# A change to a kernel

A Trainium2 kernel in raw Bass. Each change is traced through the code before it is run; then its result is given, and at the end why.

## The inputs

From the reference program:

~~~python
kernel_name = 'mk_gnn_preln_d4_gnn_r32_76f5c8'
~~~

The reference program's inputs, by name, type and shape:

~~~text
x: float32 [3125, 256]
src: int32 [53125]
dst: int32 [53125]
edge_attr_16: float32 [53125, 16]
node_vec1: float32 [3125, 1]
L0_gnn_W: float32 [256, 2]
L0_gnn_attn_l: float32 [2]
L0_gnn_attn_r: float32 [2]
L0_gnn_bias: float32 [2]
L1_gnn_weight: float32 [256, 256]
L1_gnn_bias: float32 [256]
L1_gnn_gamma: float32 [256]
L1_gnn_beta: float32 [256]
L1_gnn_running_mean: float32 [256]
L1_gnn_running_var: float32 [256]
L2_gnn_weight: float32 [256, 256]
L2_gnn_attn_l: float32 [4, 64]
L2_gnn_attn_r: float32 [4, 64]
L3_gnn_W_l: float32 [256, 256]
L3_gnn_b_l: float32 [256]
L3_gnn_W_r: float32 [256, 256]
L3_gnn_b_r: float32 [256]
L3_gnn_W_e: float32 [256, 16]
L3_gnn_att: float32 [4, 64]
L3_gnn_bias: float32 [256]
~~~

## The kernel

This version passes the check below. Parts that the changes do not touch are left out, as marked.

~~~python
from contextlib import ExitStack
import concourse.bass as bass
from concourse import mybir
F32 = mybir.dt.float32
BF16 = mybir.dt.bfloat16
I32 = mybir.dt.int32
ALU = mybir.AluOpType
ACT = mybir.ActivationFunctionType
X_AXIS = mybir.AxisListType.X
P = 128
NODES = 3125
EDGES = 53125
# ... lines 13 to 17 left out
NODE_TILES = -(-NODES // P)
LAST_ROWS = NODES - (NODE_TILES - 1) * P
EDGE_TILES = -(-EDGES // P)
ITEMS = EDGE_TILES + NODE_TILES - 1
# ... lines 22 to 43 left out
def tile_loop(eng, count, unroll, body, first=0):
    main = count // unroll
    with eng.Fori(0, main) as i:
        for u in range(unroll):
            body(i * unroll + (first + u), (first + u) % unroll, i + (first + u) // unroll)
    for t in range(first + main * unroll, first + count):
        body(t, t % unroll, t // unroll)
def build(nc, io, out):
# ... lines 52 to 55 left out
    def sem(name, kept=False):
        s = nc.alloc_semaphore(name=name)
        if not kept:
            stage_sems.append(s)
        return s
# ... lines 61 to 81 left out
    def hold(eng, who, s, value):
        eng.wait_ge(s, value)
        eng.sem_inc(idle[who], 1)
    with ctx:
        banks = ctx.enter_context(nc.psum_tensor("banks", [P, 8, 512], F32))
        bank = [banks[:, i, :] for i in range(8)]
# ... lines 88 to 192 left out
        with nc.Block() as block:
            @block.sync
            def _(sp):
                sp.dma_start(starts_i, io["tile_starts"].broadcast_to([NODE_TILES, EDGE_TILES])).then_inc(dst_loaded, 16)
# ... lines 197 to 211 left out
                sp.dma_start(tile_col[:], item_tile_d.unsqueeze(0).broadcast_to([P, ITEMS])).then_inc(tile_back, 16)
# ... lines 213 to 222 left out
            def _(pool):
                pool.iota(iota_i[:], [[1, P]], base=0, channel_multiplier=0).then_inc(consts_i, 1)
                pool.iota(pidx_i[:], [[0, 1]], base=0, channel_multiplier=1).then_inc(consts_i, 1)
                pool.iota(items_i[:], [[IPB, BLOCKS]], base=0, channel_multiplier=1).then_inc(consts_i, 1)
                pool.memset(ident[:], 0.0).then_inc(pool_chain_s, 1)
                pool.wait_ge(pool_chain_s, 1)
                pool.affine_select(out=ident[:], in_=ident[:], compare_op=ALU.not_equal, fill=1.0, base=0,
                                   pattern=[[-1, P]], channel_multiplier=1).then_inc(consts_i, 1)
                pool.wait_ge(group_ready, 1)
                for b in range(BLOCKS):
                    rows = bass.IndirectOffsetOnAxis(ap=group_i[:, b:b + 1], axis=0)
                    pool.indirect_dma_start(dst_ext_i[:, b, :], None, io["dst_ext"], rows).then_inc(lists_in[b], 16)
                    pool.indirect_dma_start(src_i[:, b, :], None, io["src_tiles"], rows).then_inc(lists_in[b], 16)
            @block.vector
            def _(dve):
# ... lines 238 to 254 left out
                last = NODE_TILES - 1
                c.link(dve.tensor_scalar(below[:, 0:last], bank[0][:, 0:last], -1.0, 0.0, ALU.add, ALU.max))
                c.link(dve.tensor_tensor(below[:, 0:last], below[:, 0:last], iota_t[:, 0:last], ALU.add))
                c.link(dve.tensor_tensor(passed[:, :, 0:last], items_f[:].unsqueeze(2).broadcast_to([IPB, BLOCKS, last]),
                                         below[0:IPB, 0:last].unsqueeze(1).broadcast_to([IPB, BLOCKS, last]), ALU.is_gt))
                c.link(dve.tensor_reduce(tile_of[:], passed[:, :, 0:last], X_AXIS, ALU.add))
# ... lines 261 to 263 left out
                c.mark(dve.tensor_tensor(tile_onehot[:], tile_of[:].unsqueeze(2).broadcast_to([IPB, BLOCKS, NODE_TILES]),
                                         iota_t[0:IPB, :].unsqueeze(1).broadcast_to([IPB, BLOCKS, NODE_TILES]), ALU.is_equal))
# ... lines 266 to 273 left out
                c.link(dve.tensor_tensor(loc, cur, base_of[:].unsqueeze(2).broadcast_to([IPB, BLOCKS, P]), ALU.subtract))
# ... lines 275 to 300 left out
            def _(pe):
# ... lines 302 to 305 left out
                for n, rows in enumerate((loc, on, lasts[:], src_f, hi_f)):
                    for b in range(BLOCKS):
                        ins = pe.transpose(bank[1 + n][:, b * IPB:(b + 1) * IPB], rows[:, b, :], ident[0:IPB, 0:IPB])
# ... lines 309 to 326 left out
        def pipelined(eng, steps):
            for i in range(NODE_TILES + max(lag for lag, _ in steps)):
                for lag, fn in steps:
                    if 0 <= i - lag < NODE_TILES:
                        t = i - lag
                        fn(t, t % 2, t // 2)
        LAG_SCALE, LAG_COLS, LAG_OUT = 2, 4, 6
# ... lines 334 to 347 left out
        def norm_tiles(dve, s, updates, copy_cols, finish, later=()):
            n = len(updates)
            def stats(t, slot, rnd):
                if updates:
                    updated, base = updates[-1][1]
                    dve.wait_ge(updated, t + base + 1)
                dve.bn_stats(stat[:, slot, :],
                             x[:, t, :]).then_inc(s.stats_ready, 1)
            def variance(t, slot, rnd):
# ... lines 357 to 360 left out
            def scale(t, slot, rnd):
                dve.wait_ge(s.std_ready, t + 1)
                dve.reciprocal(column(rstd, t), column(small[2], t)).then_inc(s.rstd_ready, 1)
            def minus_mean(t, slot, rnd):
# ... lines 365 to 369 left out
            pipelined(dve, steps[:1] + ([(n + LAG_OUT, from_products(dve, s, finish))] if finish else []) + steps[1:] + [
                (n, stats), (n + LAG_SCALE, scale)] + (
                [(n + LAG_COLS, to_columns(dve, s, copy_cols))] if copy_cols else []) + [
                (n + LAG_SCALE, minus_mean), (n, variance)] + list(later))
        def norm_rows(act, s, keep=None, later=()):
            def root(t, slot, rnd):
                act.wait_ge(s.var_ready, t + 1)
                act.activation(column(small[2], t), moments[:, slot, 1:2], ACT.Sqrt, bias=eps_col[:]).then_inc(s.std_ready, 1)
            def rows(t, slot, rnd):
                tile_x = x[:, t, :]
                kw = dict(bias=column(shift, t), scale=column(rstd, t))
# ... lines 381 to 385 left out
            pipelined(act, [(0, root), (LAG_SCALE, rows)] + list(later))
        def project(pe, s, groups, keep=None):
            def turn(t, slot, rnd):
# ... lines 389 to 391 left out
                for k in range(CHUNKS):
                    rows = h_ring[:, slot, :] if keep is None else keep[:, t, :]
                    ins = pe.transpose(bank[slot][:, k * P:(k + 1) * P], rows[:, k * P:(k + 1) * P], ident[:])
# ... lines 395 to 403 left out
            pipelined(pe, [(0, turn), (1, multiply)])
# ... lines 405 to 412 left out
        class Segments:
            def __init__(self, name):
                self.rows = sem(f"seg_rows_{name}")
# ... lines 416 to 421 left out
        def segment_max_pe(pe, s, values, heads, ready):
            pe.wait_ge(ready, 1)
            for hd in range(heads):
                for b in range(BLOCKS):
                    ins = pe.transpose(bank[hd][0:IPB, b * P:(b + 1) * P], values[:, b * IPB:(b + 1) * IPB, hd], ident[:])
                ins.then_inc(s.rows, 1)
# ... lines 428 to 447 left out
        def segment_max_dve(dve, c, s, result, heads):
# ... lines 449 to 460 left out
            dve.wait_ge(s.rows, heads)
# ... lines 462 to 517 left out
        with nc.Block() as block:
            @block.sync
            def _(sp):
                sp.dma_start(wbuf[:, :, 0:2], io["l0_w"]).then_inc(l0_loads, 16)
                sp.dma_start(attn[:], io["l0_attn"].broadcast_to([P, 6])).then_inc(l0_loads, 16)
                sp.dma_start(gate[:], io["gate"]).then_inc(l0_loads, 16)
                sp.wait_ge(terms_made, 1)
                sp.dma_start(node_terms_d.unsqueeze(0), node_terms.rearrange("p k n -> p (k n)")).then_inc(a5_out, 16)
# ... lines 526 to 563 left out
            def _(dve):
# ... lines 565 to 571 left out
                def keep_z(t, slot, rnd):
                    dve.tensor_copy(z[:, bass.ds(t, 1), :].rearrange("p a k -> p (a k)"), bank[2 + slot][:, 0:2]
# ... lines 574 to 588 left out
        CHUNK = 4
        CHUNK_EDGES = CHUNK * P
        EDGE_CHUNKS = ITEMS // CHUNK
        VALS = 2 * NODE_TILES
# ... lines 593 to 595 left out
        place_ring = sb("place_ring", [P, 2, 2, CHUNK_EDGES], BF16)
        picked = flat(acc[:])[:, 200:600].rearrange("p (s u v n) -> p s u v n", s=2, u=CHUNK, v=2)
        er_parts = flat(acc[:])[:, 800:800 + 3 * ITEMS // 2].bitcast(BF16).rearrange("p (w k) -> p w k", k=3)
        er_rest = spare[:, 0:2 * ITEMS].rearrange("p (k w) -> p k w", k=2)
        er_picked = spare[:, 2048:2048 + 3 * ITEMS].rearrange("p (w k) -> p w k", k=3)
        er_edges = spare[:, 3584:3584 + ITEMS]
        er_turned = spare[0:NODE_TILES, 1024:1024 + P]
        tiles_turned = spare[0:NODE_TILES, 1280:1280 + ITEMS]
        er_items = bank[7][:, 0:ITEMS]
        edge_vals = maxima
        er_turned_ready = sem("er_turned_ready")
        er_rows_ready = sem("er_rows_ready")
        er_items_ready = sem("er_items_ready")
        er_split = sem("er_split")
        rows_in = [sem(f"rows_in{u}") for u in range(ROW_SLOTS)]
        place_ready = sem("place_ready")
# ... lines 612 to 617 stand in the diff
        MASKS = EDGE_CHUNKS // SPLITS
        off_tile = flat(g_ring)[:, 0:400].rearrange("p (s k u n) -> p s k u n", s=2, k=2, u=CHUNK)
        tile_mask = flat(g_ring)[:, 400:400 + MASKS * CHUNK * NODE_TILES].rearrange("p (s u n) -> p s u n", s=MASKS, u=CHUNK)
        distances = sem("distances")
        with nc.Block() as block:
            @block.scalar
            def _(act):
                def mask(t, slot):
                    if not (isinstance(t, int) and t < MASKS):
                        act.wait_ge(picks_done, t - (MASKS - 1))
# ... lines 628 to 636 stand in the diff
                    if not (isinstance(t, int) and t < 2):
                        hold(pool, "pool", masks_done, t - 1)
                    pool.tensor_tensor(off_tile[:, slot, 0, :, :],
                                       hi_col[:, bass.ds(t * CHUNK, CHUNK)].unsqueeze(2).broadcast_to([P, CHUNK, NODE_TILES]),
                                       iota_t[:].unsqueeze(1).broadcast_to([P, CHUNK, NODE_TILES]), ALU.subtract
                                       ).then_inc(distances, 1)
                    pool.wait_ge(distances, t * 2 + 1)
                    pool.tensor_tensor(off_tile[:, slot, 1, :, :], off_tile[:, slot, 0, :, :], off_tile[:, slot, 0, :, :], ALU.mult
                                       ).then_inc(distances, 1)
                distance(0, 0)
                distance(1, 1)
                tile_loop(pool, EDGE_CHUNKS - 2, MASKS, lambda t, u, rnd: distance(t, u % 2), first=2)
            @block.sync
            def _(sp):
                def load(t, slot, rnd):
                    if not (isinstance(t, int) and t < ROW_SLOTS):
                        sp.wait_ge(place_ready, t - (ROW_SLOTS - 1))
                    for k, d in enumerate((src_rows_d, dst_rows_d)):
                        sp.dma_start(edge_rows[:, slot, k, :],
                                     d[bass.ds(t * CHUNK_EDGES, CHUNK_EDGES)].unsqueeze(0).broadcast_to([P, CHUNK_EDGES])
                                     ).then_inc(rows_in[slot], 16)
                for t in range(ROW_SLOTS):
                    load(t, t, 0)
                tile_loop(sp, EDGE_CHUNKS - ROW_SLOTS, ROW_SLOTS, load, first=ROW_SLOTS)
            @block.tensor
            def _(pe):
                pe.transpose(bank[6][0:NODE_TILES, 0:P], node_vals[:, 2, :], ident[:])
                for b in range(BLOCKS):
                    ins = pe.transpose(bank[4][0:NODE_TILES, b * IPB:(b + 1) * IPB], tile_onehot[:, b, :], ident[0:IPB, 0:IPB])
                ins.then_inc(er_turned_ready, 1)
                pe.wait_ge(er_rows_ready, 1)
                pe.matmul(er_items, er_turned, tiles_turned, start=True, stop=True).then_inc(er_items_ready, 1)
                pe.wait_ge(er_split, 1)
                def pick(t, slot, rnd):
# ... lines 671 to 676 stand in the diff
                            pe.matmul(bank[slot][:, u * VALS:(u + 1) * VALS], place_ring[:, slot, 0, e],
                                      node_parts[:, part, :], start=(part == 0), stop=(part == 2))
                        ins = pe.matmul(bank[slot][:, CHUNK * VALS + u * 3:CHUNK * VALS + u * 3 + 3], place_ring[:, slot, 1, e],
                                        er_parts[:, bass.ds(t * CHUNK + u, 1), :].rearrange("p a k -> p (a k)"), start=True, stop=True)
                    ins.then_inc(vals_ready, 1)
                pick(0, 0, 0)
                pick(1, 1, 0)
                tile_loop(pe, EDGE_CHUNKS - 2, 2, pick, first=2)
            @block.vector
            def _(dve):
                c = Chain(dve, "stage3_dve")
                dve.wait_ge(er_turned_ready, 1)
                c.mark(dve.tensor_copy(er_turned, bank[6][0:NODE_TILES, 0:P]))
                c.link(dve.tensor_copy(tiles_turned, bank[4][0:NODE_TILES, 0:ITEMS]))
                dve.sem_inc(er_rows_ready, 1)
                dve.wait_ge(er_items_ready, 1)
                c.link(dve.tensor_copy(er_parts[:, :, 0], er_items))
                c.link(dve.tensor_tensor(er_rest[:, 0, :], er_items, er_parts[:, :, 0], ALU.subtract))
                c.link(dve.tensor_copy(er_parts[:, :, 1], er_rest[:, 0, :]))
                c.link(dve.tensor_tensor(er_rest[:, 1, :], er_rest[:, 0, :], er_parts[:, :, 1], ALU.subtract))
                c.link(dve.tensor_copy(er_parts[:, :, 2], er_rest[:, 1, :]))
                dve.sem_inc(er_split, 1)
                def places(t, slot, row_slot, rnd):
                    dve.wait_ge(rows_in[row_slot], rnd * 32 + 32)
                    if not (isinstance(t, int) and t < 2):
                        dve.wait_ge(vals_ready, t - 1)
                    dve.tensor_scalar(place_ring[:, slot, :, :].rearrange("p k e -> p (k e)"),
                                      edge_rows[:, row_slot, :, :].rearrange("p k e -> p (k e)"),
                                      p_index[:], None, ALU.is_equal).then_inc(place_ready, 1)
                def pick(t, mask_slot):
                    slot = mask_slot % 2
                    dve.wait_ge(vals_ready, t + 1)
                    dve.wait_ge(masks_done, t + 1)
# ... lines 710 to 718 stand in the diff
                                      ).then_inc(reduced, 1)
                def three(t, u, rnd):
                    places(t, u % 2, u % ROW_SLOTS, rnd * (MASKS // ROW_SLOTS) + u // ROW_SLOTS)
                    pick(t - 1, (u - 1) % MASKS)
                    add(t - 2, u % 2)
                places(0, 0, 0, 0)
                places(1, 1, 1, 0)
                pick(0, 0)
                three(2, 2, 0)
                three(3, 3, 0)
                tile_loop(dve, EDGE_CHUNKS - 4, MASKS, three, first=4)
                pick(EDGE_CHUNKS - 1, (EDGE_CHUNKS - 1) % MASKS)
                for t in (EDGE_CHUNKS - 2, EDGE_CHUNKS - 1):
                    add(t, t % 2)
# ... lines 733 to 747 left out
        with nc.Block() as block:
# ... lines 749 to 763 left out
            def _(dve):
# ... lines 765 to 768 left out
                c.link(dve.tensor_tensor(er_edges, er_picked[:, :, 0], er_picked[:, :, 1], ALU.add))
                c.link(dve.tensor_tensor(er_edges, er_edges, er_picked[:, :, 2], ALU.add))
# ... lines 771 to 795 left out
        near_b = place_ring[:].rearrange("p a b e -> p (a b e)").rearrange("p (s u n) -> p s u n", s=2, n=P)
# ... lines 797 to 805 left out
        with nc.Block() as block:
            @block.vector
            def _(dve):
                c = Chain(dve, "stage5_dve")
                for t in range(0, SUM_GROUPS, 2):
                    if t >= 4:
                        dve.wait_ge(sums_ready0, t - 3)
                    dve.tensor_tensor(onehot_b[:, t // 2 % 2, :, :],
                                      iota_b[:].unsqueeze(1).broadcast_to([P, GROUP, P]),
                                      dst_col[:, t * GROUP:(t + 1) * GROUP].unsqueeze(2).broadcast_to([P, GROUP, P]),
# ... lines 816 to 857 left out
            def _(act):
                def keep(k):
                    act.wait_ge(sums_ready0, (k + 1) * SPAN)
                    act.copy(sums_by_part[:, k * SPAN * GROUP:(k + 1) * SPAN * GROUP, :, :].rearrange("p a k v -> p (a k v)"),
                             bank[4 + k % 2][:, 0:SPAN * GROUP * 12]).then_inc(sums_free0, 1)
                for t in range(1, SUM_GROUPS, 2):
# ... lines 864 to 866 left out
                    for half in range(2):
                        act.wait_ge(near_made, 2 * n + half + 1)
                        act.activation(near_b[:, n % 2, half * 4:half * 4 + 4, :].rearrange("p u n -> p (u n)"), bank[n % 2 * 2 + half][:, :],
                                       ACT.Relu, bias=ones[:, 0:1], scale=-1.0).then_inc(odd_ready, 1)
# ... lines 871 to 896 left out
        with nc.Block() as block:
            @block.sync
            def _(sp):
                sp.dma_start(wbuf[:, :, 0:FEAT], io["l1_w"]).then_inc(l1_loads, 16)
                sp.dma_start(norm1[:], io["l1_norm"]).then_inc(l1_loads, 16)
                def store(t, slot, rnd):
                    sp.wait_ge(s1.out_free, t + 3)
                    sp.dma_start(gcn_table[bass.ds(t * P, P), :],
                                 h[:, bass.ds(t, 1), :].rearrange("p a f -> p (a f)")).then_inc(gcn_stored, 16)
                tile_loop(sp, NODE_TILES, 5, store)
# ... lines 907 to 922 left out
            def _(act):
# ... lines 924 to 928 left out
                def scale(t, slot, rnd):
                    act.activation(h[:, t, :], bank[2 + slot][:, 0:FEAT], ACT.Identity, scale=column(dinv, t)).then_inc(s1.out_free, 1)
                norm_rows(act, s1, later=[(LAG_SCALE + 2, from_products(act, s1, scale))])
            @block.vector
            def _(dve):
# ... lines 934 to 958 left out
                def add_gated(t, slot, rnd):
                    tile_x = x[:, bass.ds(t, 1), :].rearrange("p a f -> p (a f)")
                    dve.scalar_tensor_tensor(out=tile_x, in0=h[:, bass.ds(t, 1), :].rearrange("p a f -> p (a f)"),
                                             scalar=gate_out[:, bass.ds(t, 1)], in1=tile_x,
# ... lines 963 to 1007 left out
        def item_tiles(eng, t0, n, table=None, top=NODE_TILES - 1):
            _, tiles = nc.values_load_multi_w_load_instructions((table or item_tile)[0:1, bass.ds(t0, n)], engines=(eng.engine,),
# ... lines 1010 to 1012 left out
        with nc.Block() as block:
            @block.gpsimd
            def _(pool):
                for e in range(EDGE_TILES):
                    if e >= RING:
                        pool.wait_ge(summed1, e - RING + 1)
                    pool.indirect_dma_start(edge_ring[:, e % ROWS_KEPT, 0:FEAT], None, gcn_table,
                                            bass.IndirectOffsetOnAxis(ap=edge_src[:, e:e + 1], axis=0)).then_inc(rows1_in[e % RING], 16)
            @block.sync
            def _(sp):
                sp.dma_start(edge_of, edge_tile_d.unsqueeze(0)).then_inc(edge_of_in, 16)
                for dst, name in ((wbuf[:, :, 0:FEAT], "l2_w"), (wt2, "l2_wt"), (attn2[:], "l2_attn")):
                    sp.dma_start(dst, io[name]).then_inc(l2_loads, 16)
                sp.dma_start(row_b[:], io["l1_bias"].broadcast_to([P, FEAT])).then_inc(l2_loads, 16)
                def store_places(c):
                    sp.wait_ge(placed1, c + 1)
                    sp.dma_start(places_d[c, :, :], place_ring[:, c % 2, 0, :]).then_inc(places_out[c % 2], 16)
                for c in range(EDGE_CHUNKS):
                    slot = c % 2
                    if c >= 2:
                        sp.wait_ge(summed1, (c - 1) * CHUNK)
                    if c < EDGE_TILES // CHUNK:
                        at = c * CHUNK % ROWS_KEPT
                        sp.dma_start(edge_ring[:, at:at + CHUNK, FEAT:GCN_COLS],
                                     io["edge_attr"][c * CHUNK:(c + 1) * CHUNK, :].rearrange("u (e f) -> e u f", e=P)
# ... lines 1038 to 1041 left out
                    sp.wait_ge(onehot1, (c + 1) * CHUNK)
                    sp.dma_start(onehots_d[c, :, :], onehot[:, slot * CHUNK:(slot + 1) * CHUNK, :].rearrange("p u n -> p (u n)")
# ... lines 1044 to 1046 left out
                store_places(EDGE_CHUNKS - 1)
                for u in range(2):
                    sp.wait_ge(onehots_out[u], 16 * EDGE_CHUNKS // 2)
                    sp.wait_ge(places_out[u], 16 * EDGE_CHUNKS // 2)
            @block.scalar
            def _(act):
                def load_attrs(k):
                    act.dma_start(attr_in[:, k % 2, :], io["attr_t"][:, k * SPLIT:(k + 1) * SPLIT]).then_inc(attr_loaded[k % 2], 16)
                def part(k, n):
                    if n == 0:
                        act.wait_ge(attr_loaded[k % 2], 16 * (k // 2 + 1))
                        if k >= 2:
                            act.wait_ge(parts_out[k % 2], 48 * (k // 2))
                        act.copy(attr_parts[:, k % 2, 0, :], attr_in[:, k % 2, :]).then_inc(part_ready, 1)
                    else:
                        act.wait_ge(rest_made, 2 * k + n)
                        act.copy(attr_parts[:, k % 2, n, :], attr_rest[:, k % 2, n - 1, :]).then_inc(part_ready, 1)
                    lo, hi = n * 3, min(n * 3 + 3, PAIRS)
                    act.wait_ge(part_ready, 3 * k + n + 1)
                    act.dma_start(attr_parts_d[lo:hi, :, k * SPLIT:(k + 1) * SPLIT].rearrange("b p c -> p b c"),
                                  attr_parts[:, k % 2, n:n + 1, :].broadcast_to([P, hi - lo, SPLIT])).then_inc(parts_out[k % 2], 16)
                act.copy(acc[:, :, 0:FEAT], h[:]).then_inc(own_rows_in, 1)
                def place(c):
# ... lines 1070 to 1072 left out
                    act.activation(place_ring[:, c % 2, 0, :], bank[4 + c % 2][:, :], ACT.Relu, bias=ones[:, 0:1], scale=-1.0).then_inc(placed1, 1)
                load_attrs(0)
                load_attrs(1)
                for c in range(EDGE_CHUNKS):
                    for k in range(SPLITS):
                        for n, at in enumerate((0, 16, 26)):
                            if (k * SPLIT_STEP + at) // CHUNK == c:
                                part(k, n)
# ... lines 1081 to 1086 left out
            def _(pe):
                def fold():
# ... lines 1089 to 1101 left out
                for t in range(ITEMS):
# ... lines 1103 to 1105 left out
                    if t == FOLD_AT:
                        fold()
                    if t % CHUNK == 2:
                        far(t // CHUNK)
                    if u % CHUNK == 0 and t < EDGE_TILES:
                        pe.wait_ge(attrs_landed[u // CHUNK], 16 * (t // RING + 1))
# ... lines 1112 to 1116 left out
                    pe.matmul(bank[u % ACC_BANKS][:, 0:GCN_COLS], onehot[:, u, :],
                              edge_ring[:, bass.ds(slots_at[t % G], 1), :].rearrange("p a f -> p (a f)"), start=True, stop=True
                              ).then_inc(summed1, 1)
            @block.vector
            def _(dve):
                c = Chain(dve, "stage7_dve")
                def make_onehot(t):
                    if t >= RING:
                        dve.wait_ge(summed1, t - RING + 1)
                        dve.wait_ge(onehots_out[t // CHUNK % 2], 16 * (t // RING))
                    dve.tensor_scalar(onehot[:, t % RING, :], iota_b[:], dst_col[:, t:t + 1], None, ALU.is_equal).then_inc(onehot1, 1)
                def rest(k, n):
# ... lines 1129 to 1151 left out
                for t in range(ITEMS):
# ... lines 1153 to 1156 left out
                    into = acc[:, bass.ds(tiles[t % 4], 1), 0:GCN_COLS].rearrange("p a f -> p (a f)")
# ... lines 1158 to 1167 left out
                    if k < SPLITS and at == 12:
                        rest(k, 0)
                    if k < SPLITS and at == 22:
                        rest(k, 1)
# ... lines 1172 to 1178 left out
        with nc.Block() as block:
            @block.sync
            def _(sp):
                def store(t, slot, rnd):
                    sp.wait_ge(s2.out_free, t + 3)
                    sp.dma_start(l2_table[bass.ds(t * P, P), :], row_ring[:, slot, :]).then_inc(rows_out[slot], 16)
                    sp.dma_start(logit_table[bass.ds(t * P, P), :], row_ring[:, slot, FEAT:L2_COLS]).then_inc(rows_out[slot], 16)
                tile_loop(sp, NODE_TILES, 2, store)
# ... lines 1187 to 1189 left out
            def _(act):
                def keep(t, slot, rnd):
                    if t >= 2:
                        act.wait_ge(rows_out[slot], rnd * 32)
                    act.copy(row_ring[:, slot, :], bank[2 + slot][:, 0:L2_COLS]).then_inc(s2.out_free, 1)
                turned_copy = to_columns(act, s2, lambda slot: act.copy(flat(ht_ring[:, slot, :, :]), bank[slot][:, 0:FEAT]))
                norm_rows(act, s2, later=[(LAG_SCALE + 1, turned_copy), (LAG_SCALE + 2, from_products(act, s2, keep))])
# ... lines 1197 to 1200 left out
            def _(dve):
                c = Chain(dve, "stage8_dve")
                def scale(t, slot, rnd):
                    rows = acc[:, bass.ds(t, 1), 0:FEAT].rearrange("p a f -> p (a f)")
                    dve.scalar_tensor_tensor(out=rows, in0=rows, scalar=dinv[:, bass.ds(t, 1)], in1=row_b[:],
                                             op0=ALU.mult, op1=ALU.add).then_inc(scaled_in, 1)
                def add(t, slot, rnd):
                    rows = acc[:, bass.ds(t, 1), 0:FEAT].rearrange("p a f -> p (a f)")
                    tile_x = x[:, bass.ds(t, 1), :].rearrange("p a f -> p (a f)")
                    dve.wait_ge(scaled_in, t + 1)
                    dve.scalar_tensor_tensor(out=tile_x, in0=rows, scalar=0.0, in1=tile_x,
                                             op0=ALU.max, op1=ALU.add).then_inc(x2_done, 1)
                norm_tiles(dve, s2, [(scale, (scaled_in, 0)), (add, (x2_done, 0))], None, None)
                c.link(dve.tensor_tensor(loop_attr[:], acc[:, :, FEAT:GCN_COLS],
                                         small[0][:].unsqueeze(2).broadcast_to([P, NODE_TILES, EDGE_DIM]), ALU.mult))
# ... lines 1216 to 1287 left out
        with nc.Block() as block:
            @block.sync
            def _(sp):
# ... lines 1291 to 1299 left out
                sp.dma_start(row_b[:], io["l3_att"].broadcast_to([P, FEAT])).then_inc(l3_loads, 16)
                sp.dma_start(edge_tile, edge_tile_d.unsqueeze(0)).then_inc(edge_tile_in, 16)
                with nc.allow_non_contiguous_dma(reason="small tables, once"):
                    sp.dma_start(mins, masks_d.rearrange("i k e -> i (k e)")[:, 3 * P - 1:3 * P + 1].unsqueeze(0).broadcast_to([HEADS, ITEMS, 2])
                                 ).then_inc(consts_in, 16)
                    sp.dma_start(first_loc[:], dst_rows_d.rearrange("(g x) -> x g", x=G * P)[0:1, :].broadcast_to([P, GROUPS])
                                 ).then_inc(consts_in, 16)
                    sp.dma_start(first_reset, masks_d.rearrange("(g i) k e -> (i k e) g", i=G)[0:1, :].broadcast_to([P, GROUPS])
# ... lines 1308 to 1329 left out
            def _(pool):
                pool.iota(head_pattern, [[1, HEADS], [0, G]], base=0, channel_multiplier=0).then_inc(patterns_drawn, 1)
                pool.iota(item_pattern, [[0, HEADS], [1, G]], base=0, channel_multiplier=0).then_inc(patterns_drawn, 1)
                pool.wait_ge(idx2_in, 32)
                for k in range(GROUPS2):
                    for t in range(k * G2, (k + 1) * G2):
                        pool.indirect_dma_start(side_logits[:, t, :], None, logit_table,
                                                bass.IndirectOffsetOnAxis(ap=idx2[:, 0, t:t + 1], axis=0)).then_inc(sides_in[k], 16)
                    for t in range(k * G2, (k + 1) * G2):
                        pool.indirect_dma_start(acc[:, t, 0:L2_COLS], None, l2_table,
                                                bass.IndirectOffsetOnAxis(ap=idx2[:, 1, t:t + 1], axis=0)).then_inc(rows2_in[k], 16)
            @block.tensor
            def _(pe):
# ... lines 1343 to 1369 left out
                def multiply(t, slot, rnd):
# ... lines 1371 to 1376 left out
                    left, right = bank[2 + slot * 2][:, 0:L3_COLS], bank[3 + slot * 2][:, 0:L3_COLS]
# ... lines 1378 to 1380 left out
                    for k in range(CHUNKS):
                        pe.matmul(left, ht_ring[:, slot, k, :], wbuf[:, k, 0:L3_COLS], start=(k == 0), stop=False)
                    pe.matmul(left, ones_b, bias_rows[:, 0:L3_COLS], start=False, stop=True).then_inc(s3.projected, 1)
                pipelined(pe, [(0, turn), (1, multiply)])
            @block.scalar
            def _(act):
# ... lines 1387 to 1390 left out
                def next_exps(t, slot, rnd):
                    if t % G2 == G2 - 1 and t + 1 < NODE_TILES:
                        exps((t + 1) // G2)
                def root(t, slot, rnd):
                    act.wait_ge(s3.var_ready, t + 1)
                    act.activation(column(small[2], t), moments[:, slot, 1:2], ACT.Sqrt, bias=eps_col[:]).then_inc(s3.std_ready, 1)
                def rows(t, slot, rnd):
                    act.wait_ge(s3.norm_ready, t + 1)
                    if t >= 2:
                        act.wait_ge(s3.turned, t - 1)
                        act.wait_ge(base3, t - 1)
                    act.activation(h_ring[:, slot, :], x[:, t, :], ACT.Relu, bias=column(shift, t), scale=column(rstd, t)
                                   ).then_inc(s3.rows_ready, 1)
                def left(t, slot, rnd):
                    act.wait_ge(s3.projected, t + 1)
                    act.copy(h[:, t, :], bank[2 + slot * 2][:, 0:FEAT])
                    act.copy(xl_linear[:, t, :], bank[2 + slot * 2][:, FEAT:L3_COLS]).then_inc(left_ready, 1)
                def part(k):
                    def copy(t, slot, rnd):
                        act.wait_ge((s3.projected, rest_ready)[k], t + 1)
                        act.copy(xr_parts[:, t, k, :], (bank[3 + slot * 2][:, 0:L3_COLS], rest_ring[:, slot, :])[k]).then_inc(parts_made[k], 1)
# ... lines 1412 to 1419 stand in the diff
                c.link(dve.memset(heads_of[:], 0.0))
                dve.wait_ge(l3_loads, 16 * 12)
                half = P // 2
                for f in range(CHUNKS):
                    for n in range(2):
                        c.mark(dve.tensor_copy(heads_of[n * half:(n + 1) * half, f, 2 * f + n:2 * f + n + 1],
                                               attt[n * half:(n + 1) * half, f:f + 1]))
                dve.wait_ge(c.sem, c.n)
                dve.sem_inc(heads3_ready, 1)
                c.mark(dve.tensor_scalar(row_b[:], row_b[:], 1.0 - NEG_GAT, None, ALU.mult))
                dve.wait_ge(folded3, 1)
                for n in range(2):
                    at = n * CHUNKS * HEADS
                    c.mark(dve.tensor_scalar(wbuf[:, :, n * L3_COLS + FEAT:(n + 1) * L3_COLS],
                                             bank[6][:, at:at + CHUNKS * HEADS].rearrange("p (k n) -> p k n", k=CHUNKS),
# ... lines 1435 to 1470 left out
                def group_logits(k):
# ... lines 1472 to 1478 left out
                    dve.tensor_tensor(weights, weights, small[0][:, ts].unsqueeze(2).broadcast_to([P, G2, HEADS]), ALU.subtract
                                      ).then_inc(less2, 1)
                def group_shares(k):
# ... lines 1482 to 1486 left out
                    c.link(dve.tensor_tensor(weights, weights, small[1][:, ts].unsqueeze(2).broadcast_to([P, G2, HEADS]), ALU.mult))
                def softmax(t, slot, rnd):
# ... lines 1489 to 1494 left out
                def weigh(t, slot, rnd):
                    dve.tensor_tensor(head_rows_of(t), head_rows_of(t), alpha[:, t, :].unsqueeze(2).broadcast_to([P, HEADS, HEAD_DIM]), ALU.mult
                                      ).then_inc(tile_weighed, 1)
                def fold(t, slot, rnd):
                    rows = head_rows_of(t)
                    dve.wait_ge(tile_weighed, t + 1)
                    dve.tensor_tensor(rows[:, 0:2, :], rows[:, 0:2, :], rows[:, 2:4, :], ALU.add).then_inc(tile_folded, 1)
                def mean(t, slot, rnd):
                    rows = head_rows_of(t)
# ... lines 1504 to 1506 left out
                    dve.tensor_tensor(mean_head[:, slot, :], rows[:, 0, :], rows[:, 1, :], ALU.add).then_inc(tile_meaned, 1)
                def add_mean(t, slot, rnd):
                    tile_x = x[:, t, :].rearrange("p (h d) -> p h d", h=HEADS)
                    dve.wait_ge(tile_meaned, t + 1)
                    dve.tensor_tensor(tile_x, tile_x, mean_head[:, slot, :].unsqueeze(1).broadcast_to([P, HEADS, HEAD_DIM]), ALU.add
                                      ).then_inc(x3_done, 1)
                def stats(t, slot, rnd):
# ... lines 1514 to 1517 left out
                def variance(t, slot, rnd):
# ... lines 1519 to 1522 left out
                def scale(t, slot, rnd):
                    dve.wait_ge(s3.std_ready, t + 1)
                    dve.reciprocal(column(rstd, t), column(small[2], t)).then_inc(s3.rstd_ready, 1)
                def minus_mean(t, slot, rnd):
                    dve.wait_ge(s3.rstd_ready, t + 1)
                    dve.scalar_tensor_tensor(out=column(shift, t), in0=moments[:, slot, 0:1], scalar=-1.0, in1=column(rstd, t),
                                             op0=ALU.mult, op1=ALU.mult).then_inc(s3.norm_ready, 1)
                def base(t, slot, rnd):
                    dve.wait_ge(s3.rows_ready, t + 1)
                    dve.tensor_tensor(x[:, t, :], x[:, t, :], h_ring[:, slot, :], ALU.add).then_inc(base3, 1)
                def rest(t, slot, rnd):
                    dve.wait_ge(parts_made[0], t + 1)
                    if t >= 2:
                        dve.wait_ge(last_ready, t - 1)
                        dve.wait_ge(parts_made[1], t - 1)
                    dve.tensor_tensor(rest_ring[:, slot, :], bank[3 + slot * 2][:, 0:L3_COLS], xr_parts[:, t, 0, :], ALU.subtract
                                      ).then_inc(rest_ready, 1)
                def last(t, slot, rnd):
                    dve.wait_ge(parts_made[1], t + 1)
# ... lines 1542 to 1550 stand in the diff
                c.mark(dve.scalar_tensor_tensor(out=first_place, in0=first_reset, scalar=0.0, in1=first_place,
                                                op0=ALU.is_equal, op1=ALU.mult))
                c.link(dve.tensor_copy(att_cols.rearrange("p (h d) -> p h d", h=HEADS)[:, :, 0:HEAD_DIM],
                                       row_b[:].rearrange("p (h d) -> p h d", h=HEADS)))
        free_sems(middle_sems)
        late_sems = clear_sems()
        own_logits = sb("own_logits", [P, NODE_TILES, HEADS])
        PAIR_STEPS = ITEMS // 2
        QUADS = ITEMS // 4
        GQ = G // 4
        GP = G // 2
        OWN_PAIRS = (NODE_TILES + 1) // 2
        OWN_FIRST = 8
        slots = arena[:, :].rearrange("p (s f) -> p s f", s=SLOTS)
# ... lines 1565 to 1570 left out
        own_attr_last = place_ring[:].rearrange("p a b e -> p (a b e)").bitcast(F32)[0:EDGE_DIM, 0:512].rearrange("p (s e) -> p s e", s=2)
# ... lines 1572 to 1579 left out
        attrs_turned = place_ring[:, :, 1, :].rearrange("p s (u e) -> p s u e", u=4)
# ... lines 1581 to 1631 left out
        def own_at(s, offset):
            first, rest = divmod(s - offset, 2)
            if rest == 0 and 0 <= first < OWN_FIRST:
                return [first]
            o, rest = divmod(s - offset - PAIR_STEPS, 2)
            return [o + OWN_FIRST] if rest == 0 and 0 <= o < OWN_PAIRS - OWN_FIRST else []
# ... lines 1638 to 1647 left out
        def groups_at(s, offset):
            g, rest = divmod(s - offset, GP)
            return [g] if rest == 0 and 0 <= g < GROUPS else []
        def quads_at(s, offset):
            q, rest = divmod(s - offset, 2)
            return [q] if rest == 0 and 0 <= q < QUADS else []
        with nc.Block() as block:
            @block.gpsimd
            def _(pool):
                for t in range(ITEMS):
# ... lines 1658 to 1666 left out
                    pool.indirect_dma_start(slots[:, t % SLOTS, :], None, l3_table,
                                            bass.IndirectOffsetOnAxis(ap=src_idx[:, t:t + 1], axis=0)
                                            ).then_inc(rows3_in[t % (SLOTS // 2)], 16)
            @block.sync
            def _(sp):
                tiles = {}
                def load_attrs(t):
# ... lines 1674 to 1677 left out
                    sp.dma_start(attrs_turned[:, t // 4 % 2, t % 4, :],
                                 pair_rows[:, bass.ds(tiles[t // 4][t % 4], 1), :].rearrange("k a e -> k (a e)")
                                 ).then_inc(attrs3_in[t % 8], 16)
                def load_places(q):
                    if q >= 2:
                        sp.wait_ge(summed3, 2 * q - 2)
                    sp.dma_start(place_ring[:, q % 2, 0, :], places_d[q, :, :]).then_inc(places3_in[q % 2], 16)
# ... lines 1685 to 1717 left out
            def _(pe):
                tiles = {}
                def sums(s):
# ... lines 1721 to 1726 left out
                    for j in range(2):
                        t = 2 * s + j
                        into = bank[s % 2 * 2 + j][:, 0:L3_COLS]
                        places = place_ring[:, q % 2, 0, t % 4 * P:(t % 4 + 1) * P]
                        for k in range(3):
                            pe.matmul(into, places, xr_parts[:, bass.ds(tiles[t // G][t % G], 1), k, :].rearrange("p a f -> p (a f)"),
# ... lines 1733 to 1817 left out
            def _(act):
                def bend_pair(into, sums):
                    into = into.rearrange("p i (h d) -> p i h d", h=HEADS)
                    act.activation(into[:, :, :, 0:HEAD_DIM], sums[:, :, 0:FEAT].rearrange("p i (h d) -> p i h d", h=HEADS), ACT.Relu)
                    return act.copy(into[:, :, :, HEAD_DIM], sums[:, :, FEAT:L3_COLS])
# ... lines 1823 to 1830 left out
                def own_copy(o):
# ... lines 1832 to 1835 left out
                    act.copy(own_attr(o)[:, 0:n], own_turned_bank(o)[0:EDGE_DIM, 0:n]).then_inc(own_copied, 1)
                def own_bend(o):
# ... lines 1838 to 1842 left out
                    first = own_first_bank(o)
                    bend_pair(own_soft(o), banks[:, first:first + len(own_tiles(o)), :]).then_inc(own_bent, 1)
                def weights(g):
                    act.wait_ge(weights_in, g + 1)
                    if g >= 1:
                        act.activation(factor[:], bank[4][:, 368:368 + HEADS], ACT.Exp, scale=first_place[:, g:g + 1]).then_inc(factored3, 1)
                    act.activation(shares3[:, g % 2, :, 0:HEADS].rearrange("p i h -> p h i"),
                                   bank[4][:, 208:208 + ROWS].rearrange("p (h i) -> p h i", h=HEADS), ACT.Exp).then_inc(exped3, 1)
                def beside(q):
# ... lines 1852 to 1857 left out
                    for j in range(4):
                        t = 4 * q + j
                        for hd in range(DVE_HEADS, HEADS):
                            d = slice(hd * HEAD_DIM, (hd + 1) * HEAD_DIM)
                            act.activation(weighted[:, t % 8, d], slots[:, t % SLOTS, d], ACT.Identity,
                                           scale=shares3[:, g % 2, 4 * k + j, hd:hd + 1])
                def shares_beside(q):
                    g, k = divmod(q, GQ)
                    act.wait_ge(deposited3, g + 1)
                    act.copy(weighted[:, q % 2 * 4:q % 2 * 4 + 4, FEAT:OUT_COLS], shares3[:, g % 2, 4 * k:4 * k + 4, :]).then_inc(beside3, 1)
# ... lines 1868 to 1881 left out
            def _(dve):
# ... lines 1883 to 1886 left out
                def by_att(rows, n):
                    return dve.tensor_tensor(rows, rows, att_cols.unsqueeze(1).broadcast_to([P, n, L3_COLS]), ALU.mult)
# ... lines 1889 to 1913 left out
                def mask(g):
                    dve.wait_ge(reduced3, GQ * (g + 1))
                    dve.tensor_tensor(edge_logits[:, g % 2, :, :], edge_logits[:, g % 2, :, :],
                                      off_col[:, g * G:(g + 1) * G].unsqueeze(1).broadcast_to([P, HEADS, G]), ALU.add).then_inc(masked3, 1)
                def scans(g):
# ... lines 1919 to 1924 left out
                    dve.tensor_tensor(ends3[:], run[:, P - 1:P + 1].unsqueeze(2).broadcast_to([ROWS, 2, HEADS]),
                                      head_cols[:].unsqueeze(1).broadcast_to([ROWS, 2, HEADS]), ALU.mult).then_inc(ends_ready, 1)
# ... lines 1927 to 1937 left out
                def top(g):
# ... lines 1939 to 1942 left out
                    c.link(dve.tensor_tensor(picked3[:], bank[4][0:ROWS, 168:168 + 2 * G].rearrange("p (w i) -> p w i", w=2),
                                             item_cols.unsqueeze(1).broadcast_to([ROWS, 2, G]), ALU.mult))
# ... lines 1945 to 1958 left out
                def deposit(g):
# ... lines 1960 to 1962 left out
                    dve.tensor_tensor(shares3[:, g % 2, :, HEADS:2 * HEADS].rearrange("p i h -> p h i"),
                                      bank[4][:, 288:288 + ROWS].rearrange("p (h i) -> p h i", h=HEADS),
                                      last_col[:, g * G:(g + 1) * G].unsqueeze(1).broadcast_to([P, HEADS, G]), ALU.mult).then_inc(deposited3, 1)
                def rescale(g):
# ... lines 1967 to 1970 left out
                    at = bass.ds(tiles[g][0], 1)
                    rows = acc[:, at, 0:FEAT].rearrange("p a (h d) -> p (a h) d", h=HEADS)
                    dve.tensor_tensor(rows, rows, factor[:].unsqueeze(2).broadcast_to([P, HEADS, HEAD_DIM]), ALU.mult)
# ... lines 1974 to 1976 left out
                def weigh(q):
# ... lines 1978 to 1985 left out
                    dve.tensor_tensor(weighted[:, q % 2 * 4:q % 2 * 4 + 4, 0:cols].rearrange("p i (h d) -> p i h d", h=DVE_HEADS),
                                      slots[:, at:at + 4, 0:cols].rearrange("p i (h d) -> p i h d", h=DVE_HEADS),
                                      shares3[:, g % 2, 4 * k:4 * k + 4, 0:DVE_HEADS].unsqueeze(3).broadcast_to([P, 4, DVE_HEADS, HEAD_DIM]),
                                      ALU.mult).then_inc(weighed3, 1)
                def add(t):
                    if t // G not in tiles:
                        tiles[t // G] = item_tiles(dve, t, G)
                    into = acc[:, bass.ds(tiles[t // G][t % G], 1), 0:OUT_COLS].rearrange("p a f -> p (a f)")
# ... lines 1994 to 1999 left out
                for s in range(LAST_STEP + 1):
# ... lines 2001 to 2020 left out
                    for g in groups_at(s, 11):
                        mask(g)
# ... lines 2023 to 2030 left out
                    for q in quads_at(s, 18):
                        weigh(q)
# ... lines 2033 to 2056 left out
        def rows_of(table, t, cols=FEAT):
            return table[:, bass.ds(t, 1), 0:cols].rearrange("p a f -> p (a f)")
        def heads_view(ap):
            return ap.rearrange("p (h d) -> p h d", h=HEADS)
        def head_scale(n, t):
            return share[n][:, t, :].unsqueeze(2).broadcast_to([P, HEADS, HEAD_DIM])
        with nc.Block() as block:
            @block.sync
            def _(sp):
# ... lines 2066 to 2068 left out
                def write(t, slot, rnd):
                    sp.wait_ge(result, t + 1)
                    sp.dma_start(out[bass.ds(t * P, P), :], rows_of(x, t)).then_inc(written, 16)
                tile_loop(sp, NODE_TILES - 1, 4, write)
# ... lines 2073 to 2076 left out
            def _(pe):
# ... lines 2078 to 2088 left out
                pipelined(pe, [(0, join)])
            @block.scalar
            def _(act):
# ... lines 2092 to 2094 left out
                def weigh_own(t, slot, rnd):
                    if not by_dve(t):
                        for hd in range(HEADS):
                            d = slice(hd * HEAD_DIM, (hd + 1) * HEAD_DIM)
                            ins = act.activation(h[:, t, d], h[:, t, d], ACT.Identity, scale=share[1][:, t, hd:hd + 1])
# ... lines 2100 to 2106 left out
                pipelined(act, [(0, weigh_own), (2, sigmoid)])
            @block.vector
            def _(dve):
# ... lines 2110 to 2128 left out
                def weigh(t, slot, rnd):
                    rows = heads_view(acc[:, t, 0:FEAT])
# ... lines 2131 to 2133 left out
                    dve.tensor_tensor(rows, rows, head_scale(0, t), ALU.mult).then_inc(sum_weighed, 1)
# ... lines 2135 to 2145 left out
                pipelined(dve, [(0, weigh), (3, times), (1, join), (4, add_silu)])
# ... lines 2147 to 2152 left out
    before = np.full(1, -1, a["dst"].dtype)
# ... lines 2154 to 2203 left out
~~~

## The check

Each version is built for the chip and then run in the instruction-level simulator with its race detector on. The run must end, and the outputs must be finite and agree with the reference within bounds. A version can fail by a data race, a semaphore race, a deadlock, NaN or inf, wrong values, a read of memory that it has not written, or a refusal by the build. The simulator fills memory that was never written with NaN and refuses most reads of bytes that still belong to an earlier tile.

## Change 1, to the kernel above

~~~diff
--- before.py
+++ after.py
@@ -612,6 +612,7 @@
         vals_ready = sem("vals_ready")
         masks_done = sem("masks_done")
         picks_done = sem("picks_done")
+        second_kept = sem("second_kept")
         reduced = sem("reduced")
         SPLIT = 512
         SPLITS = ATTR_COLS // SPLIT
@@ -628,9 +629,18 @@
                     act.wait_ge(distances, t * 2 + 2)
                     act.activation(tile_mask[:, slot, :, :], off_tile[:, slot % 2, 1, :, :], ACT.Relu, scale=-1.0, bias=ones[:, 0:1]
                                    ).then_inc(masks_done, 1)
+                def keep_second(t, slot):
+                    act.wait_ge(vals_ready, t + 1)
+                    act.copy(er_picked[:, bass.ds(t * CHUNK, CHUNK), :].rearrange("p u k -> p (u k)"),
+                             bank[slot][:, CHUNK * VALS:CHUNK * VALS + CHUNK * 3]).then_inc(second_kept, 1)
                 for t in range(MASKS):
                     mask(t, t)
-                tile_loop(act, EDGE_CHUNKS - MASKS, MASKS, lambda t, slot, rnd: mask(t, slot), first=MASKS)
+                def mask_and_keep(t, slot, rnd):
+                    keep_second(t - MASKS, slot % 2)
+                    mask(t, slot)
+                tile_loop(act, EDGE_CHUNKS - MASKS, MASKS, mask_and_keep, first=MASKS)
+                for t in range(EDGE_CHUNKS - MASKS, EDGE_CHUNKS):
+                    keep_second(t, t % 2)
             @block.gpsimd
             def _(pool):
                 def distance(t, slot):
@@ -671,6 +681,7 @@
                     pe.wait_ge(place_ready, t + 1)
                     if not (isinstance(t, int) and t < 2):
                         pe.wait_ge(picks_done, t - 1)
+                        hold(pe, "pe", second_kept, t - 1)
                     for u in range(CHUNK):
                         e = slice(u * P, (u + 1) * P)
                         for part in range(3):
@@ -710,9 +721,8 @@
                     if not (isinstance(t, int) and t < 2):
                         dve.wait_ge(reduced, t - 1)
                     dve.tensor_tensor(picked[:, slot, :, :, :], bank[slot][:, 0:CHUNK * VALS].rearrange("p (u v n) -> p u v n", u=CHUNK, v=2),
-                                      tile_mask[:, mask_slot, :, :].unsqueeze(2).broadcast_to([P, CHUNK, 2, NODE_TILES]), ALU.mult)
-                    dve.tensor_copy(er_picked[:, bass.ds(t * CHUNK, CHUNK), :].rearrange("p u k -> p (u k)"),
-                                    bank[slot][:, CHUNK * VALS:CHUNK * VALS + CHUNK * 3]).then_inc(picks_done, 1)
+                                      tile_mask[:, mask_slot, :, :].unsqueeze(2).broadcast_to([P, CHUNK, 2, NODE_TILES]), ALU.mult
+                                      ).then_inc(picks_done, 1)
                 def add(t, slot):
                     hold(dve, "dve", picks_done, t + 1)
                     dve.tensor_reduce(edge_vals[:, bass.ds(t * CHUNK, CHUNK), 0:2], picked[:, slot, :, :, :], X_AXIS, ALU.add
@@ -1412,8 +1422,8 @@
                     return copy
                 turned_copy = to_columns(act, s3, lambda slot: act.copy(flat(ht_ring[:, slot, :, :]), bank[slot][:, 0:FEAT]))
                 exps(0)
-                pipelined(act, [(0, next_exps), (1, root), (LAG_SCALE + 1, rows), (LAG_SCALE + 2, turned_copy), (LAG_SCALE + 3, part(0)),
-                                (LAG_SCALE + 3, left), (LAG_SCALE + 4, part(1))])
+                pipelined(act, [(0, next_exps), (LAG_SCALE + 1, rows), (LAG_SCALE + 2, turned_copy), (LAG_SCALE + 3, part(0)),
+                                (LAG_SCALE, root), (LAG_SCALE + 3, left), (LAG_SCALE + 4, part(1))])
             @block.vector
             def _(dve):
                 c = Chain(dve, "stage9_dve")
@@ -1542,9 +1552,9 @@
                     dve.tensor_tensor(xr_parts[:, t, 2, :], rest_ring[:, slot, :], xr_parts[:, t, 1, :], ALU.subtract
                                       ).then_inc(last_ready, 1)
                 group_logits(0)
-                pipelined(dve, [(0, softmax), (0, weigh), (LAG_SCALE + 4, rest), (0, fold), (LAG_SCALE + 5, last), (0, mean),
-                                (LAG_SCALE + 2, base), (0, add_mean), (LAG_SCALE + 1, scale), (1, stats), (LAG_SCALE + 1, minus_mean),
-                                (1, variance)])
+                pipelined(dve, [(LAG_SCALE + 1, scale), (0, softmax), (LAG_SCALE + 1, minus_mean), (0, weigh), (1, stats),
+                                (0, fold), (LAG_SCALE + 4, rest), (1, variance), (0, mean), (LAG_SCALE + 5, last),
+                                (0, add_mean), (LAG_SCALE + 2, base)])
                 dve.wait_ge(consts_in, 48)
                 c.mark(dve.tensor_scalar(first_place, first_loc[:], p_index[:], None, ALU.is_equal))
                 c.link(dve.memset(att_cols, 1.0))
~~~

### Trace

1. Hunks in order.
 (a) New semaphore `second_kept`.
 (b) ACT gains `keep_second`: it reads `bank[slot][:, 200:212]`, writes `er_picked` (in `spare`) and increments `second_kept`. The mask loop body becomes `mask_and_keep`, and a tail loop follows.
 (c) PE's `pick` gains `hold(pe, "pe", second_kept, t - 1)`.
 (d) DVE's `pick` loses its `tensor_copy`; `picks_done` moves to the `tensor_tensor`.
 (e) Stage 9 ACT: `root` goes from lag 1 to lag 2 and sits after `part(0)`.
 (f) Stage 9 DVE: same steps and lags, new order, with `scale` and `minus_mean` early and `base` last.

2. Constants. EDGE_TILES = 416, NODE_TILES = 25, ITEMS = 440, EDGE_CHUNKS = 110, VALS = 50, so the copy covers columns 200 to 211, inside one bank. MASKS depends on ATTR_COLS, which is left out. The existing `u % 2` and `mask_slot % 2` use with loop variables need an even MASKS; 10 serves as the example.

3. Do the slots of `keep_second` match PE's? The first loop trip has t = 10, slot 0: `keep_second(0, 0)` reads bank 0, which PE's `pick(0, 0, 0)` writes. t = 11 gives chunk 1 and bank 1. t = 57 gives slot 7, chunk 47, bank 1; 47 is odd. The last loop trip, t = 109, keeps chunk 99. The tail keeps 100 to 109 with `t % 2`. All 110 chunks are kept once. With t = 109, `er_picked` items 436 to 439 are written, the last of 440. Each item row holds 3 values and the copy has 12 per partition on both sides.

4. Is the operand legal? ACT may read PSUM and write SBUF. `er_picked` spans `spare` columns 2048 to 3367. Its neighbours are `er_rest` at 0 to 879, `er_turned` from 1024, `tiles_turned` from 1280 to 1719, and `er_edges` from 3584. No overlap.

5. Is a bank overwritten before ACT's copy? PE at t = 2 waits `picks_done` 1 and `second_kept` 1, so the multiply and the copy for chunk 0 are both done. At t = 60 it needs 59 of each, so chunk 58 is done on both engines, in the same bank. Both increments hang on the reading instructions. `second_kept` is incremented only by ACT, in order. The wait in `keep_second`, `vals_ready` at t + 1, covers the last matmul of the chunk, because matmuls complete in order.

6. Does the earlier `picks_done` release anything too soon? Its users are PE's bank reuse (now joined by `second_kept`), ACT's mask reuse (the mask is read by the `tensor_tensor` only) and `add` (reads `picked` only). All three need just the multiply. The count stays one per chunk.

7. Does ACT's new order close a cycle? ACT runs masks 0 to 9, keep 0, mask 10, keep 1, mask 11. Keep k needs PE pick k, which needs `place_ready` k + 1, `picks_done` k - 1 and keeps up to k - 2. DVE's `places(k)` needs `vals_ready` k - 1. DVE's pick k needs mask k, issued ten masks ahead. Between keep k - 2 and keep k - 1 stands mask k + 8, which needs `picks_done` k - 1, that is DVE pick k - 2, and that needs only chunk k - 2. Pool's `distance(t)` needs `masks_done` t - 1, behind ACT's front. At the tail, keeps 100 to 109 follow the last mask, 109, which needs pick 99. No cycle appears.

8. `idle["pe"]`: the table of `idle` is in left-out lines; the printed calls use "pool" and "dve". Nothing printed shows whether a "pe" entry exists, so the step rests on no finding.

9. Two engines on one bank: DVE's multiply reads columns 0 to 199 of `bank[slot]` after `vals_ready` t + 1, and ACT's copy reads columns 200 to 211 of the same bank after the same value. Nothing orders the two. The Trainium skill's page on PSUM says that on silicon ScalarE and VectorE reading one bank and quadrant together raise `PSUM_COLLISION`, disjoint columns included. This is a real hazard for hardware. Under the stated check, both accesses are reads of disjoint bytes, so no value depends on their order; only a detector that models read-against-read bank use would refuse it. The printed text does not settle whether it does.

10. Who reads `er_picked`? DVE in the next block: `dve.tensor_tensor(er_edges, er_picked[:, :, 0], er_picked[:, :, 1], ALU.add)`. Earlier the writer was DVE itself. No printed wait names `second_kept` for chunks 108 and 109. Most of lines 733 to 768 are left out; the ordering rests on the block's end.

11. Stage 9, overwriting: `moments` has two slots. `variance(t)` runs at DVE trip t + 1, later in the trip than `scale(t - 2)` and `minus_mean(t - 2)`. `scale(t - 2)` waits `std_ready` t - 1, so ACT's `root(t - 2)` has read the slot. `minus_mean` waits `rstd_ready`. `base` is last, and `rows(t)` waits `base3` t - 1 before it reuses an `h_ring` slot. `rest(t)` still waits `last_ready` and `parts_made[1]`.

12. Stage 9, cycles. DVE trip 10 opens with `scale(7)`, needing ACT's `root(7)` in ACT trip 9. Ahead of it in that trip are `rows(6)`, needing `minus_mean(6)` (DVE trip 9) and `base(4)` (DVE trip 8); `turned_copy(5)`; and `part(0)` of 4, needing PE's multiply 4, whose turn 5 needs `rows(5)` of ACT trip 8. ACT trip 8 ended with `part(1)` of 2, needing `rest(2)`, DVE trip 8. `root(7)` needs `variance(7)`, DVE trip 8. All precede DVE trip 10. `rest(4)` in trip 10 needs `part(0)` of 4 in ACT trip 9, and `last(3)` needs `part(1)` of 3, at the end of ACT trip 9 after `root(7)`. Both hold. First trips: DVE trip 3 opens with `scale(0)`, `root(0)` is in ACT trip 2, and `variance(0)` in DVE trip 1. Last: `scale(24)` at DVE trip 27, `root(24)` at ACT trip 26, `variance(24)` at DVE trip 25.

13. `next_exps`: at a group's last tile t, `exps` stands in front of `root(t - 2)`, which DVE needs at trip t + 1, now before `softmax(t + 1)`. So the next group's logits must be issued by `softmax(t)` at the latest. The lines of `softmax` are left out; `group_logits(0)` ahead of the pipeline is consistent with a one-group lead.

14. Weighing. The counts, slots and both pipelines hold where printed. The riskiest new access is ACT's copy out of `bank[slot]` beside DVE's read: against PE it is closed by `hold(pe, "pe", second_kept, t - 1)`, while against DVE it is an unordered pair of reads, a hazard on silicon that a detector may or may not count. A pass is the likelier forecast, with a bank conflict as the main alternative.

Verdict before the run: it passes the check (chance of passing: 62 in 100).

### Result

The version failed with a data race.

~~~text
PsumBankConflict: PSUM bank conflict (core 0): Activation READ(banks) and the earlier DVE READ(banks) both use PSUM bank 0, partitions 0-31, and nothing orders them: the earlier instruction is DVE instruction #223 and engine Activation is only synchronized with DVE instructions through #221.
Prior Instruction I-1663 : DVE TensorTensor wait:S[masks_done]>=1 out=[dt.float32@acc_set+200:[[6800, 128], [1, 200]]] in=[dt.float32@banks_set:[[4096, 128], [1, 200]], dt.float32@arena_set+7440:[[11440, 128], [25, 4], [0, 2], [1, 25]]] op=AluOpType.mult  update:S[picks_done]++1
Current Instruction I-988 : ACT TensorCopy out=[dt.float32@xr_parts_set:R[Activation_tmp_997][[9750, 128], [1, 12]]] in=[dt.float32@banks_set+200:[[4096, 128], [1, 12]]]  update:S[second_kept]++1
  F
~~~

## Trying a fix

Step 9 found this: DVE's multiply, #223, and `keep_second`'s copy into `xr_parts_set` both read bank 0, partitions 0-31, while Activation is synchronized with DVE only through #221. The copy must wait for that multiply; `picks_done` at `t + 1` supplies this and, through DVE's wait, `vals_ready`.

~~~diff
--- before.py
+++ after.py
@@ -631,5 +631,5 @@
                                    ).then_inc(masks_done, 1)
                 def keep_second(t, slot):
-                    act.wait_ge(vals_ready, t + 1)
+                    act.wait_ge(picks_done, t + 1)
                     act.copy(er_picked[:, bass.ds(t * CHUNK, CHUNK), :].rearrange("p u k -> p (u k)"),
                              bank[slot][:, CHUNK * VALS:CHUNK * VALS + CHUNK * 3]).then_inc(second_kept, 1)
~~~

Each copy now follows DVE's multiply of its chunk, and PE still waits for both before reuse. DVE's pick k needs mask k, ahead of keep k on ACT, and PE pick k, which needs only keeps through k - 2, so no cycle appears. Risks left are the handover of `er_picked` to the next block and the reordered stage 9 around `exps`, whose partner lines in `softmax` are left out. A pass is likelier. Chance of passing: 80 in 100.

The patched version passed the check.

The pass confirms that `picks_done` at `t + 1` orders the two reads and that the order closes no cycle; the patched version was not run on a chip. It cures the fault. It gives up the overlap of a chunk's copy with its multiply. "The copy must wait for that multiply" is too strong: moving the copied columns, three per item and twelve per chunk, to banks that DVE's multiply does not read is another place to mend.

## Why change 1 failed

The deciding rule is the one on the Trainium skill's PSUM page, which the check applies: two engines may not touch one bank and quadrant at once, reads and disjoint columns included. Before the change both reads stood on DVE's own queue, so ACT read no part of that bank there. A chip would be harmed when the reads overlap: the page reports the collision error on every execute for ScalarE-read with VectorE-read, and colliding readers mostly get wrong data.

The trace in hindsight. Step 9 found the exact pair and cited the right rule, then dropped it: "only a detector that models read-against-read bank use would refuse it". It was assumed that a race needs a value that depends on order, although the skill page says that a colliding read mostly returns wrong data. For chunk 0 the first printed `picks_done` wait of ACT that covers the multiply is in `mask(10)`, taking step 2's example of ten masks, and it stands after `keep_second(0, 0)`. Step 14 then ranked this certain lack of order below a pass.

Step 5 checked the bank only against PE's overwrite.

Step 10's open question about `er_picked` in the later block is no second fault under the check: the patched version adds no wait there, and it passed.

To carry over. When an access to a PSUM bank, read or write, moves to another engine, check that something, such as a semaphore or the block's end, orders it against every other engine's access to that bank and quadrant, or that the accesses use different banks or different quadrants. Disjoint columns and read-only access do not make it safe.
